# A change to a kernel

A Trainium2 kernel in Tile for eight cores. Each change is traced through the code before it is run; then its result is given, and at the end why.

## The reference

~~~python
import numpy as np
import jax
import jax.numpy as jnp
def _softmax(x, axis=-1):
    return jax.nn.softmax(x, axis=axis)
def _gelu(x):
    return jax.nn.gelu(x, approximate=True)
def _silu(x):
    return jax.nn.silu(x)
def _sigmoid(x):
    return jax.nn.sigmoid(x)
def _layernorm(x, axis=-1, eps=1e-5):
    m = jnp.mean(x, axis=axis, keepdims=True)
    v = jnp.var(x, axis=axis, keepdims=True)
    return (x - m) / jnp.sqrt(v + eps)
def _scatter_add(tgt, idx, src, axis=0):
    return tgt.at[idx].add(src)
def _segment_sum(src, seg, n):
    return jax.ops.segment_sum(src, seg, n)
kernel_name = 'mk_conv_seq_d1_conv_nhwc512_e2e14b'
def setup_float32(seed: int = 0):
    np.random.seed(seed)
    _w = jnp.asarray
    def _rec_inputs():
        import jax
        import jax.numpy as jnp
        _gk = jax.random.key(0)
        x = 7.22e-05 + 1 * jax.random.normal(jax.random.fold_in(_gk, 1), (16, 32, 32, 512), jnp.float32)
        return x
    x = _rec_inputs()
    def _L0_conv_setup():
        import jax, jax.numpy as jnp
        import numpy as np
        GROUPS = 32
        EPS = 0.001
        def group_norm(x, gamma, beta):
            B, H, W, C = x.shape
            g = GROUPS
            xg = x.reshape(B, H, W, g, C // g)
            mean = jnp.mean(xg, axis=(1, 2, 4), keepdims=True)
            var = jnp.var(xg, axis=(1, 2, 4), keepdims=True)
            xn = (xg - mean) * jax.lax.rsqrt(var + EPS)
            xn = xn.reshape(B, H, W, C)
            return xn * gamma + beta
        key = jax.random.key(0)
        ks = jax.random.split(key, 8)
        B, H, W, C = (16, 32, 32, 512)
        s = C ** (-0.5)
        return {'x': jax.random.normal(ks[0], (B, H, W, C), jnp.float32), 'gamma': jnp.ones((C,), jnp.float32), 'beta': jnp.zeros((C,), jnp.float32), 'wq': jax.random.normal(ks[1], (C, C), jnp.float32) * s, 'bq': jnp.zeros((C,), jnp.float32), 'wk': jax.random.normal(ks[2], (C, C), jnp.float32) * s, 'bk': jnp.zeros((C,), jnp.float32), 'wv': jax.random.normal(ks[3], (C, C), jnp.float32) * s, 'bv': jnp.zeros((C,), jnp.float32), 'wp': jax.random.normal(ks[4], (C, C), jnp.float32) * s, 'bp': jnp.zeros((C,), jnp.float32), 'index': 0}
    _L0_conv_all = _L0_conv_setup()
    _L0_conv_in = {k: v for k, v in _L0_conv_all.items() if k in ('gamma', 'beta', 'wq', 'bq', 'wk', 'bk', 'wv', 'bv', 'wp', 'bp', )}
    del _L0_conv_all
    return {
        "x": x,
        "L0_conv_gamma": _L0_conv_in["gamma"],
        "L0_conv_beta": _L0_conv_in["beta"],
        "L0_conv_wq": _L0_conv_in["wq"],
        "L0_conv_bq": _L0_conv_in["bq"],
        "L0_conv_wk": _L0_conv_in["wk"],
        "L0_conv_bk": _L0_conv_in["bk"],
        "L0_conv_wv": _L0_conv_in["wv"],
        "L0_conv_bv": _L0_conv_in["bv"],
        "L0_conv_wp": _L0_conv_in["wp"],
        "L0_conv_bp": _L0_conv_in["bp"],
    }
def reference_float32(x, L0_conv_gamma, L0_conv_beta, L0_conv_wq, L0_conv_bq, L0_conv_wk, L0_conv_bk, L0_conv_wv, L0_conv_bv, L0_conv_wp, L0_conv_bp):
    import jax
    import jax.numpy as jnp
    def _L0_conv_ref(x, gamma, beta, wq, bq, wk, bk, wv, bv, wp, bp, index):
        import jax, jax.numpy as jnp
        import numpy as np
        GROUPS = 32
        EPS = 0.001
        def group_norm(x, gamma, beta):
            B, H, W, C = x.shape
            g = GROUPS
            xg = x.reshape(B, H, W, g, C // g)
            mean = jnp.mean(xg, axis=(1, 2, 4), keepdims=True)
            var = jnp.var(xg, axis=(1, 2, 4), keepdims=True)
            xn = (xg - mean) * jax.lax.rsqrt(var + EPS)
            xn = xn.reshape(B, H, W, C)
            return xn * gamma + beta
        B, H, W, C = x.shape
        N = H * W
        residual = x
        xn = group_norm(x, gamma, beta)
        xf = xn.reshape(B, N, C)
        q = xf @ wq + bq
        k = xf @ wk + bk
        v = xf @ wv + bv
        scores = jnp.einsum('bnc,bmc->bnm', q, k) * C ** (-0.5)
        attn = jax.nn.softmax(scores, axis=-1)
        out = jnp.einsum('bnm,bmc->bnc', attn, v)
        out = out @ wp + bp
        return out.reshape(B, H, W, C) + residual
    def _gn(v, G=32, eps=1e-5):
        B_, H_, W_, C_ = v.shape
        g = v.reshape(B_, H_, W_, G, C_ // G)
        m = jnp.mean(g, axis=(1, 2, 4), keepdims=True)
        s = jnp.var(g, axis=(1, 2, 4), keepdims=True)
        return ((g - m) / jnp.sqrt(s + eps)).reshape(v.shape)
    def _ln_c(v, eps=1e-6):
        m = jnp.mean(v, axis=-1, keepdims=True)
        s = jnp.var(v, axis=-1, keepdims=True)
        return (v - m) / jnp.sqrt(s + eps)
    def _ln_t(v, eps=1e-5):
        m = jnp.mean(v, axis=-1, keepdims=True)
        s = jnp.var(v, axis=-1, keepdims=True)
        return (v - m) / jnp.sqrt(s + eps)
    def _to_tokens(v):
        B_, H_, W_, C_ = v.shape
        return v.reshape(B_, H_ * W_, C_)
    def _from_tokens(t, like):
        return t.reshape(like.shape)
    x = _L0_conv_ref(x, L0_conv_gamma, L0_conv_beta, L0_conv_wq, L0_conv_bq, L0_conv_wk, L0_conv_bk, L0_conv_wv, L0_conv_bv, L0_conv_wp, L0_conv_bp, 0)
    return x
_drawn_inputs = setup_float32
def setup_float32(seed=0):
    import zlib
    import numpy as np
    out = dict(_drawn_inputs(seed))
    spreads = {'L0_conv_gamma': (1.0, 0.2),
     'L0_conv_beta': (0.0, 0.1),
     'L0_conv_bq': (0.0, 0.8),
     'L0_conv_bk': (0.0, 0.8),
     'L0_conv_bv': (0.0, 0.1),
     'L0_conv_bp': (0.0, 0.1)}
    factors = {}
    for name, (base, spread) in spreads.items():
        noise = np.random.default_rng([zlib.crc32(name.encode()), seed]).standard_normal(out[name].shape)
        drawn = base * np.exp(spread * noise) if base else spread * noise
        out[name] = jnp.asarray(drawn.astype(out[name].dtype))
    for name, factor in factors.items():
        out[name] = (out[name] * factor).astype(out[name].dtype)
    return out
def setup_inputs():
    return {k: jnp.asarray(v).astype(jnp.bfloat16) for k, v in setup_float32(0).items()}
def reference(**inputs):
    out = reference_float32(**{k: v.astype(jnp.float32) for k, v in inputs.items()})
    return jax.tree.map(lambda v: v.astype(jnp.bfloat16), out)
~~~

## The kernel

This version passes the check below.

~~~python
import numpy as np
import concourse.bass as bass
import concourse.tile as tile
from concourse import mybir
from concourse.libnrt import (
    PhysicalAddress,
    get_dma_mask_from_physical,
    logical_to_physical_core_id,
)
BF = mybir.dt.bfloat16
F32 = mybir.dt.float32
ACTF = mybir.ActivationFunctionType
OP = mybir.AluOpType
N_CORES = 8
NB = 2
N = 1024
C = 512
KT = 4
NT = 8
EPS = 0.001
def input_shard_spec():
    return {"x": (("core_a", "core_b", "hbm"), None, None, None)}
def kernel(tc, ins, outs):
    nc = tc.nc
    x = ins["x"].rearrange("b h w c -> b (h w) c")
    out = outs[0].rearrange("b h w c -> b (h w) c")
    PE = nc.tensor
    V = nc.vector
    S = nc.scalar
    G = nc.gpsimd
    with (
        tc.tile_pool(name="const", bufs=1) as cp,
        tc.tile_pool(name="big", bufs=1) as bp,
        tc.tile_pool(name="recv", bufs=1) as rp,
        tc.tile_pool(name="work", bufs=2) as wp_,
        tc.tile_pool(name="small", bufs=4) as sp,
        tc.tile_pool(name="psA", bufs=3, space=bass.MemoryType.PSUM) as psA,
        tc.tile_pool(name="psT", bufs=2, space=bass.MemoryType.PSUM) as psT,
        tc.tile_pool(name="psO", bufs=2, space=bass.MemoryType.PSUM) as psO,
        tc.tile_pool(name="psS", bufs=1, space=bass.MemoryType.PSUM) as psS,
        tc.tile_pool(name="wstage", bufs=1) as ws,
    ):
        ident_d = nc.inline_tensor(np.eye(128, dtype=np.float32), name="ident_c")
        grp = np.kron(np.eye(8), np.full((16, 16), 1.0 / 16)).astype(np.float32)
        grp_d = nc.inline_tensor(grp, name="grp_c")
        ident_f = cp.tile([128, 128], F32, name="ident_f")
        ident = cp.tile([128, 128], BF, name="ident")
        grpm = cp.tile([128, 128], F32, name="grpm")
        nc.scalar.dma_start(ident_f[:], ident_d[:])
        nc.scalar.dma_start(grpm[:], grp_d[:])
        V.tensor_copy(ident[:], ident_f[:])
        ones_f = cp.tile([128, 1], F32, name="ones_f")
        V.memset(ones_f[:], 1.0)
        negh = cp.tile([128, 1], F32, name="negh")
        V.memset(negh[:], -0.5)
        x_sb = [bp.tile([128, NT, C], BF, name=f"x_sb{b}") for b in range(NB)]
        def load_x(b):
            src = x[b].rearrange("(p j) c -> p j c", j=NT)
            for h in range(2):
                nc.sync.dma_start(x_sb[b][:, 4 * h : 4 * h + 4], src[:, 4 * h : 4 * h + 4])
        load_x(0)
        raw = {}
        for w in ("wq", "wk", "wv", "wp"):
            raw[w] = ws.tile([128, KT, C], BF, name=f"raw_{w}")
            nc.scalar.dma_start(
                raw[w][:], ins[f"L0_conv_{w}"].rearrange("(k p) d -> p k d", p=128)
            )
        vecs = {}
        for v in ("gamma", "beta", "bq", "bv"):
            vecs[v] = cp.tile([128, KT], BF, name=f"vec_{v}")
            nc.gpsimd.dma_start(
                vecs[v][:], ins[f"L0_conv_{v}"].rearrange("(k p) -> p k", p=128)
            )
        bp_b = cp.tile([128, C], BF, name="bp_b")
        nc.gpsimd.dma_start(
            bp_b[:], ins["L0_conv_bp"].rearrange("(o c) -> o c", o=1).broadcast_to([128, C])
        )
        load_x(1)
        gam_f = cp.tile([128, KT], F32, name="gam_f")
        bet_f = cp.tile([128, KT], F32, name="bet_f")
        V.tensor_copy(gam_f[:], vecs["gamma"][:])
        V.tensor_copy(bet_f[:], vecs["beta"][:])
        xnT = [bp.tile([128, KT, N], BF, name=f"xnT{b}") for b in range(NB)]
        def norm(b):
            for ct in range(KT):
                pt = psT.tile([128, N], BF, name="pt")
                for j in range(NT):
                    PE.transpose(
                        pt[:, j * 128 : (j + 1) * 128],
                        x_sb[b][:, j, ct * 128 : (ct + 1) * 128],
                        ident[:],
                    )
                st = sp.tile([128, 2, 6], F32, name="st")
                for h in range(2):
                    V.bn_stats(st[:, h], pt[:, h * 512 : (h + 1) * 512])
                mv = sp.tile([128, 2], F32, name="mv")
                V.bn_aggr(mv[:], st[:])
                me = sp.tile([128, 2], F32, name="me")
                V.tensor_copy(me[:, 0:1], mv[:, 0:1])
                V.scalar_tensor_tensor(
                    me[:, 1:2], mv[:, 0:1], mv[:, 0:1], mv[:, 1:2], OP.mult, OP.add
                )
                pg = psS.tile([128, 2], F32, name="pg")
                PE.matmul(pg[:], grpm[:], me[:], start=True, stop=True)
                gm = sp.tile([128, 2], F32, name="gm")
                V.tensor_copy(gm[:], pg[:])
                nv = sp.tile([128, 1], F32, name="nv")
                V.scalar_tensor_tensor(
                    nv[:], gm[:, 0:1], gm[:, 0:1], gm[:, 1:2], OP.mult, OP.subtract
                )
                ve = sp.tile([128, 1], F32, name="ve")
                V.tensor_scalar(ve[:], nv[:], -1.0, EPS, OP.mult, OP.add)
                rs = sp.tile([128, 1], F32, name="rs")
                G.tensor_tensor(rs[:], ve[:], negh[:], OP.pow)
                sc = sp.tile([128, 1], F32, name="sc")
                V.tensor_tensor(sc[:], rs[:], gam_f[:, ct : ct + 1], OP.mult)
                nb = sp.tile([128, 1], F32, name="nb")
                V.tensor_tensor(nb[:], gm[:, 0:1], sc[:], OP.mult)
                V.tensor_tensor(nb[:], bet_f[:, ct : ct + 1], nb[:], OP.subtract)
                V.tensor_scalar(xnT[b][:, ct], pt[:], sc[:], nb[:], OP.mult, OP.add)
        norm(0)
        wT = {}
        for w in ("wk", "wq", "wv"):
            wT[w] = ws.tile([128, KT, C], BF, name=f"T_{w}")
            for dt_ in range(KT):
                pt = psA.tile([128, C], BF, name="pa")
                for ct in range(KT):
                    PE.transpose(
                        pt[:, ct * 128 : (ct + 1) * 128],
                        raw[w][:, ct, dt_ * 128 : (dt_ + 1) * 128],
                        ident[:],
                    )
                S.copy(wT[w][:, dt_], pt[:])
        A = cp.tile([128, KT, C], BF, name="A")
        M = cp.tile([128, KT, C], BF, name="M")
        for dst, l, r in ((A, wT["wq"], wT["wk"]), (M, wT["wv"], raw["wp"])):
            for ct in range(KT):
                pa = psA.tile([128, C], F32, name="pa")
                for k in range(KT):
                    PE.matmul(
                        pa[:], l[:, k, ct * 128 : (ct + 1) * 128], r[:, k],
                        start=(k == 0), stop=(k == KT - 1),
                    )
                S.copy(dst[:, ct], pa[:])
        u = cp.tile([128, KT], F32, name="u")
        pu = psS.tile([128, KT], F32, name="pg")
        for ct in range(KT):
            for k in range(KT):
                PE.matmul(
                    pu[:, ct : ct + 1], wT["wk"][:, k, ct * 128 : (ct + 1) * 128],
                    vecs["bq"][:, k : k + 1], start=(k == 0), stop=(k == KT - 1),
                )
        V.tensor_copy(u[:], pu[:])
        bvb = ws.tile([128, KT, 128], BF, name="bvb")
        for k in range(KT):
            V.tensor_copy(bvb[:, k], vecs["bv"][:, k : k + 1].broadcast_to([128, 128]))
        pc = psA.tile([128, C], F32, name="pa")
        for k in range(KT):
            PE.matmul(pc[:], bvb[:, k], raw["wp"][:, k], start=(k == 0), stop=(k == KT - 1))
        crow = cp.tile([128, C], F32, name="crow")
        V.tensor_tensor(crow[:], pc[:], bp_b[:], OP.add)
        norm(1)
        groups = [list(range(N_CORES))]
        CH = 2
        NCH = NT // CH
        recv = [rp.tile([128, N_CORES - 1, CH, C], BF, name=f"recv{i}") for i in range(NCH)]
        scale = float(C) ** -0.5
        def project(b):
            tT = wp_.tile([128, KT, N], BF, name="tT", bufs=1)
            for ct in range(KT):
                for h in range(2):
                    pa = psA.tile([128, 512], F32, name="pa")
                    for k in range(KT):
                        PE.matmul(
                            pa[:], A[:, k, ct * 128 : (ct + 1) * 128],
                            xnT[b][:, k, h * 512 : (h + 1) * 512],
                            start=(k == 0), stop=(k == KT - 1),
                        )
                    S.activation(
                        tT[:, ct, h * 512 : (h + 1) * 512], pa[:], ACTF.Identity,
                        bias=u[:, ct : ct + 1],
                    )
            vv = wp_.tile([128, NT, C], BF, name="vv", bufs=1)
            for m in range(NT):
                pa = psA.tile([128, 512], F32, name="pa")
                for k in range(KT):
                    PE.matmul(
                        pa[:], xnT[b][:, k, m * 128 : (m + 1) * 128], M[:, k],
                        start=(k == 0), stop=(k == KT - 1),
                    )
                V.tensor_tensor(vv[:, m], pa[:], crow[:], OP.add)
            return tT, vv
        def scores(b, blk, tT):
            PT = wp_.tile([128, NT, 512], BF, name="PT")
            acc = wp_.tile([128, 512], F32, name="acc")
            for m in range(NT):
                pa = psA.tile([128, 512], F32, name="pa")
                for k in range(KT):
                    PE.matmul(
                        pa[:], xnT[b][:, k, m * 128 : (m + 1) * 128],
                        tT[:, k, blk * 512 : (blk + 1) * 512],
                        start=(k == 0), stop=(k == KT - 1),
                    )
                S.activation(PT[:, m], pa[:], ACTF.Exp, scale=scale)
                if m == 1:
                    V.tensor_tensor(acc[:], PT[:, 0], PT[:, 1], OP.add)
                elif m > 1:
                    V.tensor_tensor(acc[:], acc[:], PT[:, m], OP.add)
            pl = psS.tile([128, 4], F32, name="pg")
            for i in range(4):
                PE.matmul(
                    pl[:, i : i + 1], acc[:, i * 128 : (i + 1) * 128], ones_f[:],
                    start=True, stop=True,
                )
            rl = sp.tile([128, 4], F32, name="rl")
            V.reciprocal(rl[:], pl[:])
            return PT, rl
        def pv(b, blk, PT, rl, vv, send):
            for i in range(4):
                j = blk * 4 + i
                if j % CH == 0:
                    stage = wp_.tile([128, CH, C], BF, name="stage")
                po = psO.tile([128, C], F32, name="po")
                for m in range(NT):
                    PE.matmul(
                        po[:], PT[:, m, i * 128 : (i + 1) * 128], vv[:, m],
                        start=(m == 0), stop=(m == NT - 1),
                    )
                V.scalar_tensor_tensor(
                    stage[:, j % CH], po[:], rl[:, i : i + 1], x_sb[b][:, j],
                    OP.mult, OP.add,
                )
                if j % CH == CH - 1:
                    send(j // CH, stage)
        out_v = out.rearrange("(r b) (p j) c -> b p r j c", b=NB, j=NT)
        for b in range(NB):
            tT, vv = project(b)
            with tc.collective(
                replica_groups=groups, shared_outs=[r[:] for r in recv], sems=NCH, alternate_barrier_sems=True,
            ) as cc:
                def send(ch, stage):
                    js = slice(ch * CH, (ch + 1) * CH)
                    for arm in tc.SwitchCoreId(
                        [mybir.EngineType.Pool, mybir.EngineType.SP], n=512
                    ):
                        rank = arm.logical % N_CORES
                        base = arm.logical - rank
                        root = PhysicalAddress.from_phys(
                            logical_to_physical_core_id(base, arm.node_id_4, trn_type="TRN2")
                        )
                        if rank == 0:
                            inc = 0
                            for r in range(1, N_CORES):
                                src = logical_to_physical_core_id(
                                    base + r, arm.node_id_4, trn_type="TRN2"
                                )
                                inc += get_dma_mask_from_physical(src, root.phys).bit_count()
                            nc.sync.dma_start(out_v[b, :, 0, js], stage[:])
                            cc.wait_entry_barrier(synchronizes=[])
                            cc.wait_inc(cc.sems[ch], inc, acquire=[recv[ch][:]])
                            nc.sync.dma_start(out_v[b, :, 1:, js], recv[ch][:])
                        else:
                            mask = get_dma_mask_from_physical(arm.pa.phys, root.phys)
                            cc.remote_dma(
                                recv[ch][:, rank - 1], stage[:], remote_sem=cc.sems[ch],
                                pid=root.pnc, routing_id=root.rid, dma_engine_mask=mask,
                            )
                for blk in range(2):
                    PT, rl = scores(b, blk, tT)
                    pv(b, blk, PT, rl, vv, send)
~~~

## The check

Each version is built for the chip and then run in the instruction-level simulator with its race detector on. The run must end, and the outputs must be finite and agree with the reference within bounds. A version can fail by a data race, a semaphore race, a deadlock, NaN or inf, wrong values, a read of memory that it has not written, or a refusal by the build. The simulator fills memory that was never written with NaN and refuses most reads of bytes that still belong to an earlier tile. Tile gives a tile its slot at its first write; tiles of one tag take their slots in the order in which the code first writes them, while other ready work may be reordered; a deadlock over slots is found when the kernel is built.

## Change 1, to the kernel above

~~~diff
--- before.py
+++ after.py
@@ -1,3 +1,4 @@
+import ml_dtypes
 import numpy as np
 import concourse.bass as bass
 import concourse.tile as tile
@@ -11,6 +12,7 @@
 F32 = mybir.dt.float32
 ACTF = mybir.ActivationFunctionType
 OP = mybir.AluOpType
+ENG = mybir.EngineType
 N_CORES = 8
 NB = 2
 N = 1024
@@ -18,187 +20,244 @@
 KT = 4
 NT = 8
 EPS = 0.001
+QB = 256
+NQ = N // QB
+HC = C // 2
+PW = HC // 2 + 2
 def input_shard_spec():
-    return {"x": (("core_a", "core_b", "hbm"), None, None, None)}
+    row4 = (("core_a", "core_b"), None)
+    return {
+        "x": (("core_a", "core_b", "hbm"), None, None, None),
+        "L0_conv_wq": row4,
+        "L0_conv_wv": row4,
+        "L0_conv_wk": ("hbm", None),
+        "L0_conv_wp": (None, "hbm"),
+        "L0_conv_bp": ("hbm",),
+    }
 def kernel(tc, ins, outs):
     nc = tc.nc
     x = ins["x"].rearrange("b h w c -> b (h w) c")
     out = outs[0].rearrange("b h w c -> b (h w) c")
+    out_v = out.rearrange("(r b) (p j) c -> b p r j c", b=NB, j=NT)
     PE = nc.tensor
     V = nc.vector
     S = nc.scalar
     G = nc.gpsimd
+    groups = [list(range(N_CORES))]
+    scale = float(C) ** -0.5
     with (
         tc.tile_pool(name="const", bufs=1) as cp,
         tc.tile_pool(name="big", bufs=1) as bp,
         tc.tile_pool(name="recv", bufs=1) as rp,
-        tc.tile_pool(name="work", bufs=2) as wp_,
-        tc.tile_pool(name="small", bufs=4) as sp,
+        tc.tile_pool(name="work", bufs=2) as wk_,
+        tc.tile_pool(name="small", bufs=2) as sp,
         tc.tile_pool(name="psA", bufs=3, space=bass.MemoryType.PSUM) as psA,
         tc.tile_pool(name="psT", bufs=2, space=bass.MemoryType.PSUM) as psT,
         tc.tile_pool(name="psO", bufs=2, space=bass.MemoryType.PSUM) as psO,
         tc.tile_pool(name="psS", bufs=1, space=bass.MemoryType.PSUM) as psS,
-        tc.tile_pool(name="wstage", bufs=1) as ws,
+        tc.manual_schedule(engines={ENG.PE}),
     ):
-        ident_d = nc.inline_tensor(np.eye(128, dtype=np.float32), name="ident_c")
-        grp = np.kron(np.eye(8), np.full((16, 16), 1.0 / 16)).astype(np.float32)
-        grp_d = nc.inline_tensor(grp, name="grp_c")
+        ident = cp.tile([128, 128], BF, name="ident")
         ident_f = cp.tile([128, 128], F32, name="ident_f")
-        ident = cp.tile([128, 128], BF, name="ident")
         grpm = cp.tile([128, 128], F32, name="grpm")
-        nc.scalar.dma_start(ident_f[:], ident_d[:])
-        nc.scalar.dma_start(grpm[:], grp_d[:])
-        V.tensor_copy(ident[:], ident_f[:])
+        ident_d = nc.inline_tensor(np.eye(128).astype(ml_dtypes.bfloat16), name="ident_c")
+        identf_d = nc.inline_tensor(np.eye(128, dtype=np.float32), name="identf_c")
+        grp_d = nc.inline_tensor(
+            np.kron(np.eye(8), np.full((16, 16), 1.0 / 16)).astype(np.float32), name="grp_c"
+        )
+        wq_sh = cp.tile([128, C], BF, name="wq_sh")
+        wk_sh = cp.tile([128, 2, C], BF, name="wk_sh")
+        wv_sh = cp.tile([128, C], BF, name="wv_sh")
+        wp_sh = cp.tile([128, KT, HC], BF, name="wp_sh")
+        x_sb = [bp.tile([128, NT, C], BF, name=f"x_sb{b}") for b in range(NB)]
+        x_src = [x[b].rearrange("(p j) c -> p j c", j=NT) for b in range(NB)]
+        nc.scalar.dma_start(ident[:], ident_d[:])
+        nc.sync.dma_start(wk_sh[:], ins["L0_conv_wk"].rearrange("(i p) d -> p i d", p=128))
+        nc.sync.dma_start(wq_sh[:], ins["L0_conv_wq"][:, :])
+        for q in range(4):
+            nc.sync.dma_start(x_sb[0][:, 2 * q : 2 * q + 2], x_src[0][:, 2 * q : 2 * q + 2])
+        nc.sync.dma_start(wv_sh[:], ins["L0_conv_wv"][:, :])
+        nc.sync.dma_start(wp_sh[:], ins["L0_conv_wp"].rearrange("(k p) d -> p k d", p=128))
+        for q in range(2):
+            nc.sync.dma_start(x_sb[1][:, 4 * q : 4 * q + 4], x_src[1][:, 4 * q : 4 * q + 4])
+        vecs = {}
+        for v, n in (("bq", KT), ("gamma", KT), ("beta", KT), ("bv", KT), ("bp", 2)):
+            vecs[v] = cp.tile([128, n], BF, name=f"vec_{v}")
+        nc.gpsimd.dma_start(vecs["bq"][:], ins["L0_conv_bq"].rearrange("(k p) -> p k", p=128))
+        nc.gpsimd.dma_start(grpm[:], grp_d[:])
+        for v in ("gamma", "beta", "bv", "bp"):
+            nc.gpsimd.dma_start(vecs[v][:], ins[f"L0_conv_{v}"].rearrange("(k p) -> p k", p=128))
+        nc.scalar.dma_start(ident_f[:], identf_d[:])
         ones_f = cp.tile([128, 1], F32, name="ones_f")
         V.memset(ones_f[:], 1.0)
-        negh = cp.tile([128, 1], F32, name="negh")
+        ones_b = cp.tile([128, 1], BF, name="ones_b")
+        V.memset(ones_b[:], 1.0)
+        negh = cp.tile([128, KT], F32, name="negh")
         V.memset(negh[:], -0.5)
-        x_sb = [bp.tile([128, NT, C], BF, name=f"x_sb{b}") for b in range(NB)]
-        def load_x(b):
-            src = x[b].rearrange("(p j) c -> p j c", j=NT)
-            for h in range(2):
-                nc.sync.dma_start(x_sb[b][:, 4 * h : 4 * h + 4], src[:, 4 * h : 4 * h + 4])
-        load_x(0)
-        raw = {}
-        for w in ("wq", "wk", "wv", "wp"):
-            raw[w] = ws.tile([128, KT, C], BF, name=f"raw_{w}")
-            nc.scalar.dma_start(
-                raw[w][:], ins[f"L0_conv_{w}"].rearrange("(k p) d -> p k d", p=128)
-            )
-        vecs = {}
-        for v in ("gamma", "beta", "bq", "bv"):
-            vecs[v] = cp.tile([128, KT], BF, name=f"vec_{v}")
-            nc.gpsimd.dma_start(
-                vecs[v][:], ins[f"L0_conv_{v}"].rearrange("(k p) -> p k", p=128)
-            )
-        bp_b = cp.tile([128, C], BF, name="bp_b")
-        nc.gpsimd.dma_start(
-            bp_b[:], ins["L0_conv_bp"].rearrange("(o c) -> o c", o=1).broadcast_to([128, C])
-        )
-        load_x(1)
+        payA = cp.tile([128, PW], F32, name="payA")
+        payM = cp.tile([128, PW], F32, name="payM")
+        GA32 = cp.tile([128, N_CORES, PW], F32, name="GA")
+        GM32 = cp.tile([128, N_CORES, PW], F32, name="GM")
+        GA = GA32[:].rearrange("p r w -> p (r w)").bitcast(BF).rearrange("p (r w) -> p r w", r=N_CORES)
+        GM = GM32[:].rearrange("p r w -> p (r w)").bitcast(BF).rearrange("p (r w) -> p r w", r=N_CORES)
+        wqT = cp.tile([128, KT, 128], BF, name="wqT")
+        wkT = cp.tile([128, KT, HC], BF, name="wkT")
+        wvT = cp.tile([128, KT, 128], BF, name="wvT")
+        def tr128(dst, src):
+            pt = psA.tile([128, KT, 128], BF, name="pa")
+            for k in range(KT):
+                PE.transpose(pt[:, k], src[:, k * 128 : (k + 1) * 128], ident[:])
+            S.copy(dst, pt[:])
+        def product(pay, lT, r):
+            pa = psA.tile([128, HC], F32, name="pa")
+            for k in range(KT):
+                PE.matmul(pa[:], lT[:, k], r[:, k], start=(k == 0), stop=(k == KT - 1))
+            V.tensor_copy(pay[:, : HC // 2].bitcast(BF), pa[:])
+        def vec_product(w, v):
+            pu = psS.tile([128, 2], F32, name="pg")
+            for i in range(2):
+                for k in range(KT):
+                    PE.matmul(
+                        pu[:, i : i + 1], w[:, k, i * 128 : (i + 1) * 128],
+                        v[:, k : k + 1], start=(k == 0), stop=(k == KT - 1),
+                    )
+            return pu
+        for i in range(2):
+            tr128(wkT[:, :, i * 128 : (i + 1) * 128], wk_sh[:, i])
+        tr128(wqT[:], wq_sh[:])
+        product(payA, wqT, wkT)
+        pu = vec_product(wkT, vecs["bq"])
+        V.tensor_copy(payA[:, HC // 2 :], pu[:])
+        xT = [bp.tile([128, KT, N], BF, name=f"xT{b}") for b in range(NB)]
+        xnT = [bp.tile([128, KT, N], BF, name=f"xnT{b}") for b in range(NB)]
+        def transpose_x(b, q):
+            pt = psT.tile([128, KT, 2, 128], BF, name="pt")
+            for jj in range(2):
+                for ct in range(KT):
+                    PE.transpose(
+                        pt[:, ct, jj], x_sb[b][:, 2 * q + jj, ct * 128 : (ct + 1) * 128], ident[:]
+                    )
+            S.copy(
+                xT[b][:, :, q * 256 : (q + 1) * 256],
+                pt[:].rearrange("p k j n -> p k (j n)"),
+            )
+        gram = psO.tile([128, KT, 128], F32, name="po")
+        sums = psO.tile([128, KT], F32, name="po")
+        for q in range(4):
+            transpose_x(0, q)
+            for j in (2 * q, 2 * q + 1):
+                for ct in range(KT):
+                    blk = x_sb[0][:, j, ct * 128 : (ct + 1) * 128]
+                    PE.matmul(gram[:, ct], blk, blk, start=(j == 0 and ct == 0),
+                              stop=(j == NT - 1), skip_group_check=True)
+                    PE.matmul(sums[:, ct : ct + 1], blk, ones_b[:],
+                              start=(j == 0 and ct == 0), stop=(j == NT - 1),
+                              skip_group_check=True)
+        me0 = sp.tile([128, 2, KT], F32, name="me")
+        junk = sp.tile([128, 128], F32, name="junk", bufs=1)
+        for ct in range(KT):
+            V.scalar_tensor_tensor(
+                junk[:], gram[:, ct], 1.0 / N, ident_f[:], OP.mult, OP.mult,
+                accum_out=me0[:, 1, ct : ct + 1],
+            )
+        V.tensor_scalar(me0[:, 0], sums[:], 1.0 / N, None, OP.mult)
         gam_f = cp.tile([128, KT], F32, name="gam_f")
         bet_f = cp.tile([128, KT], F32, name="bet_f")
+        def finish_norm(b, me):
+            pg = psS.tile([128, 2, KT], F32, name="pg")
+            PE.matmul(pg[:], grpm[:], me[:], start=True, stop=True)
+            gm = sp.tile([128, 2, KT], F32, name="gm")
+            V.tensor_copy(gm[:], pg[:])
+            m2 = sp.tile([128, KT], F32, name="m2")
+            V.tensor_tensor(m2[:], gm[:, 0], gm[:, 0], OP.mult)
+            ve = sp.tile([128, KT], F32, name="ve")
+            V.scalar_tensor_tensor(ve[:], gm[:, 1], EPS, m2[:], OP.add, OP.subtract)
+            rs = sp.tile([128, KT], F32, name="rs")
+            G.tensor_tensor(rs[:], ve[:], negh[:], OP.pow)
+            sc = sp.tile([128, KT], F32, name="sc")
+            V.tensor_tensor(sc[:], rs[:], gam_f[:], OP.mult)
+            nb = sp.tile([128, KT], F32, name="nb")
+            V.tensor_tensor(nb[:], gm[:, 0], sc[:], OP.mult)
+            V.tensor_tensor(nb[:], bet_f[:], nb[:], OP.subtract)
+            for ct in range(KT):
+                V.tensor_scalar(
+                    xnT[b][:, ct], xT[b][:, ct], sc[:, ct : ct + 1], nb[:, ct : ct + 1],
+                    OP.mult, OP.add,
+                )
         V.tensor_copy(gam_f[:], vecs["gamma"][:])
         V.tensor_copy(bet_f[:], vecs["beta"][:])
-        xnT = [bp.tile([128, KT, N], BF, name=f"xnT{b}") for b in range(NB)]
-        def norm(b):
+        finish_norm(0, me0)
+        tr128(wvT[:], wv_sh[:])
+        product(payM, wvT, wp_sh)
+        pc = vec_product(wp_sh, vecs["bv"])
+        bp_f = cp.tile([128, 2], F32, name="bp_f")
+        V.tensor_copy(bp_f[:], vecs["bp"][:])
+        V.tensor_tensor(payM[:, HC // 2 :], pc[:], bp_f[:], OP.add)
+        with tc.collective(
+            replica_groups=groups, shared_outs=[GA32[:], GM32[:]], sems=2,
+            alternate_barrier_sems=True,
+        ) as cc:
+            incA = cc.remote_dma_broadcast_einops(
+                GA32[:], payA[:], remote_sem=cc.sems[0], repeat="R p f -> S p R f"
+            )
+            incM = cc.remote_dma_broadcast_einops(
+                GM32[:], payM[:], remote_sem=cc.sems[1], repeat="R p f -> S p R f"
+            )
+            cc.wait_inc(cc.sems[0], incA, acquire=[GA32[:]])
+            cc.wait_inc(cc.sems[1], incM, acquire=[GM32[:]])
+        for q in range(4):
+            transpose_x(1, q)
+        crow = cp.tile([128, C], F32, name="crow")
+        def make_crow():
+            cb = cp.tile([128, KT, 128], F32, name="cb")
+            pcr = psA.tile([128, C], F32, name="pa")
             for ct in range(KT):
-                pt = psT.tile([128, N], BF, name="pt")
-                for j in range(NT):
-                    PE.transpose(
-                        pt[:, j * 128 : (j + 1) * 128],
-                        x_sb[b][:, j, ct * 128 : (ct + 1) * 128],
-                        ident[:],
-                    )
-                st = sp.tile([128, 2, 6], F32, name="st")
-                for h in range(2):
-                    V.bn_stats(st[:, h], pt[:, h * 512 : (h + 1) * 512])
-                mv = sp.tile([128, 2], F32, name="mv")
-                V.bn_aggr(mv[:], st[:])
-                me = sp.tile([128, 2], F32, name="me")
-                V.tensor_copy(me[:, 0:1], mv[:, 0:1])
-                V.scalar_tensor_tensor(
-                    me[:, 1:2], mv[:, 0:1], mv[:, 0:1], mv[:, 1:2], OP.mult, OP.add
-                )
-                pg = psS.tile([128, 2], F32, name="pg")
-                PE.matmul(pg[:], grpm[:], me[:], start=True, stop=True)
-                gm = sp.tile([128, 2], F32, name="gm")
-                V.tensor_copy(gm[:], pg[:])
-                nv = sp.tile([128, 1], F32, name="nv")
-                V.scalar_tensor_tensor(
-                    nv[:], gm[:, 0:1], gm[:, 0:1], gm[:, 1:2], OP.mult, OP.subtract
-                )
-                ve = sp.tile([128, 1], F32, name="ve")
-                V.tensor_scalar(ve[:], nv[:], -1.0, EPS, OP.mult, OP.add)
-                rs = sp.tile([128, 1], F32, name="rs")
-                G.tensor_tensor(rs[:], ve[:], negh[:], OP.pow)
-                sc = sp.tile([128, 1], F32, name="sc")
-                V.tensor_tensor(sc[:], rs[:], gam_f[:, ct : ct + 1], OP.mult)
-                nb = sp.tile([128, 1], F32, name="nb")
-                V.tensor_tensor(nb[:], gm[:, 0:1], sc[:], OP.mult)
-                V.tensor_tensor(nb[:], bet_f[:, ct : ct + 1], nb[:], OP.subtract)
-                V.tensor_scalar(xnT[b][:, ct], pt[:], sc[:], nb[:], OP.mult, OP.add)
-        norm(0)
-        wT = {}
-        for w in ("wk", "wq", "wv"):
-            wT[w] = ws.tile([128, KT, C], BF, name=f"T_{w}")
-            for dt_ in range(KT):
-                pt = psA.tile([128, C], BF, name="pa")
+                src = GM32[:, ct // 2, HC // 2 + ct % 2 : HC // 2 + ct % 2 + 1]
+                V.tensor_copy(cb[:, ct], src.broadcast_to([128, 128]))
+            for ct in range(KT):
+                PE.matmul(pcr[:, ct * 128 : (ct + 1) * 128], cb[:, ct], ident_f[:],
+                          start=True, stop=True)
+            V.tensor_copy(crow[:], pcr[:])
+        def project_t(b):
+            tT = wk_.tile([128, KT, N], BF, name="tT")
+            for h in range(2):
                 for ct in range(KT):
-                    PE.transpose(
-                        pt[:, ct * 128 : (ct + 1) * 128],
-                        raw[w][:, ct, dt_ * 128 : (dt_ + 1) * 128],
-                        ident[:],
-                    )
-                S.copy(wT[w][:, dt_], pt[:])
-        A = cp.tile([128, KT, C], BF, name="A")
-        M = cp.tile([128, KT, C], BF, name="M")
-        for dst, l, r in ((A, wT["wq"], wT["wk"]), (M, wT["wv"], raw["wp"])):
-            for ct in range(KT):
-                pa = psA.tile([128, C], F32, name="pa")
-                for k in range(KT):
-                    PE.matmul(
-                        pa[:], l[:, k, ct * 128 : (ct + 1) * 128], r[:, k],
-                        start=(k == 0), stop=(k == KT - 1),
-                    )
-                S.copy(dst[:, ct], pa[:])
-        u = cp.tile([128, KT], F32, name="u")
-        pu = psS.tile([128, KT], F32, name="pg")
-        for ct in range(KT):
-            for k in range(KT):
-                PE.matmul(
-                    pu[:, ct : ct + 1], wT["wk"][:, k, ct * 128 : (ct + 1) * 128],
-                    vecs["bq"][:, k : k + 1], start=(k == 0), stop=(k == KT - 1),
-                )
-        V.tensor_copy(u[:], pu[:])
-        bvb = ws.tile([128, KT, 128], BF, name="bvb")
-        for k in range(KT):
-            V.tensor_copy(bvb[:, k], vecs["bv"][:, k : k + 1].broadcast_to([128, 128]))
-        pc = psA.tile([128, C], F32, name="pa")
-        for k in range(KT):
-            PE.matmul(pc[:], bvb[:, k], raw["wp"][:, k], start=(k == 0), stop=(k == KT - 1))
-        crow = cp.tile([128, C], F32, name="crow")
-        V.tensor_tensor(crow[:], pc[:], bp_b[:], OP.add)
-        norm(1)
-        groups = [list(range(N_CORES))]
-        CH = 2
-        NCH = NT // CH
-        recv = [rp.tile([128, N_CORES - 1, CH, C], BF, name=f"recv{i}") for i in range(NCH)]
-        scale = float(C) ** -0.5
-        def project(b):
-            tT = wp_.tile([128, KT, N], BF, name="tT", bufs=1)
-            for ct in range(KT):
-                for h in range(2):
                     pa = psA.tile([128, 512], F32, name="pa")
                     for k in range(KT):
                         PE.matmul(
-                            pa[:], A[:, k, ct * 128 : (ct + 1) * 128],
+                            pa[:], GA[:, 2 * k + ct // 2, (ct % 2) * 128 : (ct % 2) * 128 + 128],
                             xnT[b][:, k, h * 512 : (h + 1) * 512],
                             start=(k == 0), stop=(k == KT - 1),
                         )
+                    u = GA32[:, ct // 2, HC // 2 + ct % 2 : HC // 2 + ct % 2 + 1]
                     S.activation(
-                        tT[:, ct, h * 512 : (h + 1) * 512], pa[:], ACTF.Identity,
-                        bias=u[:, ct : ct + 1],
-                    )
-            vv = wp_.tile([128, NT, C], BF, name="vv", bufs=1)
+                        tT[:, ct, h * 512 : (h + 1) * 512], pa[:], ACTF.Identity, bias=u
+                    )
+            return tT
+        def project_v(b):
+            vv = wk_.tile([128, NT, C], BF, name="vv")
             for m in range(NT):
                 pa = psA.tile([128, 512], F32, name="pa")
                 for k in range(KT):
                     PE.matmul(
-                        pa[:], xnT[b][:, k, m * 128 : (m + 1) * 128], M[:, k],
+                        pa[:].rearrange("p (h c) -> p h c", h=2),
+                        xnT[b][:, k, m * 128 : (m + 1) * 128],
+                        GM[:, 2 * k : 2 * k + 2, :HC],
                         start=(k == 0), stop=(k == KT - 1),
                     )
                 V.tensor_tensor(vv[:, m], pa[:], crow[:], OP.add)
-            return tT, vv
-        def scores(b, blk, tT):
-            PT = wp_.tile([128, NT, 512], BF, name="PT")
-            acc = wp_.tile([128, 512], F32, name="acc")
+            return vv
+        l_all = cp.tile([128, NB * NT], F32, name="l_all")
+        rl = cp.tile([128, NB * NT], F32, name="rl")
+        def scores(b, q, tT):
+            PT = wk_.tile([128, NT, QB], BF, name="PT", bufs=3)
+            acc = wk_.tile([128, QB], F32, name="acc")
             for m in range(NT):
-                pa = psA.tile([128, 512], F32, name="pa")
+                pa = psA.tile([128, QB], F32, name="pa")
                 for k in range(KT):
                     PE.matmul(
                         pa[:], xnT[b][:, k, m * 128 : (m + 1) * 128],
-                        tT[:, k, blk * 512 : (blk + 1) * 512],
+                        tT[:, k, q * QB : (q + 1) * QB],
                         start=(k == 0), stop=(k == KT - 1),
                     )
                 S.activation(PT[:, m], pa[:], ACTF.Exp, scale=scale)
@@ -206,65 +265,121 @@
                     V.tensor_tensor(acc[:], PT[:, 0], PT[:, 1], OP.add)
                 elif m > 1:
                     V.tensor_tensor(acc[:], acc[:], PT[:, m], OP.add)
-            pl = psS.tile([128, 4], F32, name="pg")
-            for i in range(4):
+            return PT, acc
+        stages = {}
+        def pv(b, q, i, PT, acc, vv, send, ch):
+            j = q * 2 + i
+            js, n = ch
+            if i == 0:
+                pl = psS.tile([128, 2], F32, name="pg")
+                for ii in range(2):
+                    PE.matmul(
+                        pl[:, ii : ii + 1], acc[:, ii * 128 : (ii + 1) * 128], ones_f[:],
+                        start=True, stop=True,
+                    )
+                V.tensor_copy(l_all[:, b * NT + j : b * NT + j + 2], pl[:])
+                V.reciprocal(
+                    rl[:, b * NT + j : b * NT + j + 2], l_all[:, b * NT + j : b * NT + j + 2]
+                )
+            if j == js:
+                stages["t"] = wk_.tile([128, 2, C], BF, name="stage", bufs=3)
+            stage = stages["t"]
+            po = psO.tile([128, C], F32, name="po")
+            for m in range(NT):
                 PE.matmul(
-                    pl[:, i : i + 1], acc[:, i * 128 : (i + 1) * 128], ones_f[:],
-                    start=True, stop=True,
+                    po[:], PT[:, m, i * 128 : (i + 1) * 128], vv[:, m],
+                    start=(m == 0), stop=(m == NT - 1),
                 )
-            rl = sp.tile([128, 4], F32, name="rl")
-            V.reciprocal(rl[:], pl[:])
-            return PT, rl
-        def pv(b, blk, PT, rl, vv, send):
-            for i in range(4):
-                j = blk * 4 + i
-                if j % CH == 0:
-                    stage = wp_.tile([128, CH, C], BF, name="stage")
-                po = psO.tile([128, C], F32, name="po")
-                for m in range(NT):
-                    PE.matmul(
-                        po[:], PT[:, m, i * 128 : (i + 1) * 128], vv[:, m],
-                        start=(m == 0), stop=(m == NT - 1),
-                    )
-                V.scalar_tensor_tensor(
-                    stage[:, j % CH], po[:], rl[:, i : i + 1], x_sb[b][:, j],
-                    OP.mult, OP.add,
-                )
-                if j % CH == CH - 1:
-                    send(j // CH, stage)
-        out_v = out.rearrange("(r b) (p j) c -> b p r j c", b=NB, j=NT)
+            V.scalar_tensor_tensor(
+                stage[:, j - js], po[:], rl[:, b * NT + j : b * NT + j + 1], x_sb[b][:, j],
+                OP.mult, OP.add,
+            )
+            if j == js + n - 1:
+                send(js, n, stage)
+        recv = [rp.tile([128, N_CORES - 1, 2, C], BF, name=f"recv{i}") for i in range(NT // 2)]
+        def sender(cc, b, slot_of):
+            def send(js, n, stage):
+                ch = slot_of[js]
+                dst = recv[js // 2]
+                lo = js % 2
+                for arm in tc.SwitchCoreId([ENG.Pool, ENG.SP], n=512):
+                    rank = arm.logical % N_CORES
+                    base = arm.logical - rank
+                    root = PhysicalAddress.from_phys(
+                        logical_to_physical_core_id(base, arm.node_id_4, trn_type="TRN2")
+                    )
+                    if rank == 0:
+                        inc = 0
+                        for r in range(1, N_CORES):
+                            src = logical_to_physical_core_id(
+                                base + r, arm.node_id_4, trn_type="TRN2"
+                            )
+                            inc += get_dma_mask_from_physical(src, root.phys).bit_count()
+                        nc.sync.dma_start(out_v[b, :, 0, js : js + n], stage[:, :n])
+                        cc.wait_entry_barrier(synchronizes=[])
+                        cc.wait_inc(cc.sems[ch], inc, acquire=[dst[:, :, lo : lo + n]])
+                        nc.sync.dma_start(out_v[b, :, 1:, js : js + n], dst[:, :, lo : lo + n])
+                    else:
+                        mask = get_dma_mask_from_physical(arm.pa.phys, root.phys)
+                        cc.remote_dma(
+                            dst[:, rank - 1, lo : lo + n], stage[:, :n], remote_sem=cc.sems[ch],
+                            pid=root.pnc, routing_id=root.rid, dma_engine_mask=mask,
+                        )
+            return send
+        def chunks(b):
+            sizes = [2, 2, 2, 2] if b == 0 else [2, 2, 2, 1, 1]
+            starts = np.cumsum([0] + sizes[:-1]).tolist()
+            return {j: (s, n) for s, n in zip(starts, sizes) for j in range(s, s + n)}, {
+                s: i for i, s in enumerate(starts)
+            }
+        tT = {0: project_t(0)}
+        blocks = {}
+        def sc(b, q):
+            blocks[b, q] = scores(b, q, tT[b])
+        sc(0, 0)
+        make_crow()
+        vv = {0: project_v(0)}
+        me1 = sp.tile([128, 2, KT], F32, name="me")
+        for ct in range(KT):
+            st = sp.tile([128, 2, 6], F32, name="st")
+            for h in range(2):
+                V.bn_stats(st[:, h], xT[1][:, ct, h * 512 : (h + 1) * 512])
+            mv = sp.tile([128, 2], F32, name="mv")
+            V.bn_aggr(mv[:], st[:])
+            V.tensor_copy(me1[:, 0, ct : ct + 1], mv[:, 0:1])
+            V.scalar_tensor_tensor(
+                me1[:, 1, ct : ct + 1], mv[:, 0:1], mv[:, 0:1], mv[:, 1:2], OP.mult, OP.add
+            )
         for b in range(NB):
-            tT, vv = project(b)
+            ch_of, slot_of = chunks(b)
             with tc.collective(
-                replica_groups=groups, shared_outs=[r[:] for r in recv], sems=NCH, alternate_barrier_sems=True,
+                replica_groups=groups, shared_outs=[r[:] for r in recv], sems=len(slot_of),
+                alternate_barrier_sems=True,
             ) as cc:
-                def send(ch, stage):
-                    js = slice(ch * CH, (ch + 1) * CH)
-                    for arm in tc.SwitchCoreId(
-                        [mybir.EngineType.Pool, mybir.EngineType.SP], n=512
-                    ):
-                        rank = arm.logical % N_CORES
-                        base = arm.logical - rank
-                        root = PhysicalAddress.from_phys(
-                            logical_to_physical_core_id(base, arm.node_id_4, trn_type="TRN2")
-                        )
-                        if rank == 0:
-                            inc = 0
-                            for r in range(1, N_CORES):
-                                src = logical_to_physical_core_id(
-                                    base + r, arm.node_id_4, trn_type="TRN2"
-                                )
-                                inc += get_dma_mask_from_physical(src, root.phys).bit_count()
-                            nc.sync.dma_start(out_v[b, :, 0, js], stage[:])
-                            cc.wait_entry_barrier(synchronizes=[])
-                            cc.wait_inc(cc.sems[ch], inc, acquire=[recv[ch][:]])
-                            nc.sync.dma_start(out_v[b, :, 1:, js], recv[ch][:])
-                        else:
-                            mask = get_dma_mask_from_physical(arm.pa.phys, root.phys)
-                            cc.remote_dma(
-                                recv[ch][:, rank - 1], stage[:], remote_sem=cc.sems[ch],
-                                pid=root.pnc, routing_id=root.rid, dma_engine_mask=mask,
-                            )
-                for blk in range(2):
-                    PT, rl = scores(b, blk, tT)
-                    pv(b, blk, PT, rl, vv, send)
+                send = sender(cc, b, slot_of)
+                def out_tile(q, i):
+                    PT, acc = blocks[b, q]
+                    pv(b, q, i, PT, acc, vv[b], send, ch_of[2 * q + i])
+                sc(b, 1)
+                out_tile(0, 0)
+                out_tile(0, 1)
+                sc(b, 2)
+                if b == 0:
+                    finish_norm(1, me1)
+                out_tile(1, 0)
+                out_tile(1, 1)
+                if b == 0:
+                    sc(b, 3)
+                    out_tile(2, 0)
+                    out_tile(2, 1)
+                    tT[1] = project_t(1)
+                    out_tile(3, 0)
+                    out_tile(3, 1)
+                    sc(1, 0)
+                    vv[1] = project_v(1)
+                else:
+                    out_tile(2, 0)
+                    sc(b, 3)
+                    out_tile(2, 1)
+                    out_tile(3, 0)
+                    out_tile(3, 1)
~~~

### Trace

1. The diff, hunk by hunk.
   - Header: `ml_dtypes`, `ENG`, `QB=256`, `HC=256`, `PW=130`; `wq`, `wv`, `wk`, `wp`, `bp` become sharded inputs.
   - Pools: `work` renamed `wk_`, `small` drops to 2 slots, `wstage` goes, and PE gets `manual_schedule`.
   - Loads: weight shards, x in pieces, `ident` as BF, `ident_f`, vectors, `negh` [128,4].
   - Weight products go into `payA`/`payM`; `GA32`/`GM32` receive them.
   - `transpose_x`, `gram`/`sums` in tag `po`, `me0`, `finish_norm`.
   - A new collective with 2 semaphores.
   - `make_crow`, `project_t`, `project_v`, `scores` over 256 queries, `pv` per output tile.
   - `sender`/`chunks`, with 4 and then 5 semaphores, `recv[3]` split at b=1; a hand-interleaved main order.

2. Shards. x and `out_v`'s `(r b)` fix rank r as (core_a, core_b) major, hbm minor. The shapes demand `wq` 128 rows for k=r//2 and `wk` 256 rows for h=r%2. `product(payA, wqT, wkT)` contracts d over four blocks: A[block k, half h]. The reader takes `GA[:, 2 * k + ct // 2, (ct % 2) * 128 ...]`. For k=3, ct=2 that is slot 7, columns 0:128: rows 384:512, columns 256:384 of A. This is the block needed.

3. Payload layout. A row has 130 fp32 words, the first 128 holding 256 bf16 and the last two fp32 vectors. `GA` is the bf16 view with row 260, so slot 7 begins at bf16 1820, fp32 word 910 = 7*130. The two views agree. `u` for ct=3 is word 128+1 of slot 1, and `vec_product` on rank 1 puts wk rows 256+128+p into column 1. That is c'=384+p. A bf16 pair viewed as fp32 takes its exponent from a finite bf16, so no NaN appears by reinterpretation.

4. M and crow. `wvT` against `wp_sh` gives M[block k, half h]; `GM[:, 2 * k : 2 * k + 2, :HC]` reads both halves, 512 columns, into one bank. `payM[:, HC // 2 :]` adds `bp_f` (256-entry shard, two columns). In `make_crow`, `cb[p,ct,m]` is constant in m, and against `ident_f` yields crow[n] in each output row. Four complete one-matmul groups share a bank; a later start clears only bits, which the Trainium skill's PSUM page says leaves data alone.

5. Does `gram` lose sums by sharing a bank? It is 4*128 fp32 = 2048 bytes, one bank. At j=0, ct=0, start clears the bank's bits and overwrites columns 0:128. ct=1 has start False with clear bits, so it overwrites and sets; the same for ct=2 and 3. At j=1 all bits are set and all four add; at j=7 they add the last time. `sums` is the second `po` slot, hence another bank, and follows the same pattern in four columns. The PSUM page names exactly this idiom for disjoint columns: `first_mm` only on the first matmul in the bank. No bits are lost.

6. Statistics. The diagonal of `gram` is the sum of squares over 1024 tokens; multiplication by 1/1024 and `ident_f`, summed into `me0[:, 1, ct]`, gives E[x²]. The default accumulation operation is not printed; a sum is the apparent one. One PSUM tensor input per Vector instruction is within the rule. `finish_norm` forms E+EPS-m², then pow -0.5 on GpSimd, all in SBUF. Batch 1 uses `bn_stats` on `xT[1]` in 512-element halves and mean²+var, the same quantities.

7. Token order. `transpose_x` puts j=2q+jj at columns q*256+jj*128. Query block q covers j=2q and 2q+1, and `pv` takes `PT[:, m, i * 128 ...]` for j=2q+i with `x_sb[b][:, j]`. For q=3, i=1: j=7, columns 896:1024. Keys and `vv[:, m]` use the same order. `rl` column b*8+j is written as a pair at i=0 before its two reads.

8. PSUM space and slots. 3+2+2+1 = 8 banks. With PE in written order, can a slot wait on a later PE instruction? `po`: gram and sums are both finished and read by Vector before the first `pv`. `pg`: pu, pg, pc, pl each have a Vector reader and no later PE dependency before release. `pa`: each tile is drained by Scalar or Vector; `pcr` needs `cb`, from received data only. No such wait is found.

9. SBUF slots. `acc` has 2: blocks (0,0) and (0,1) fill them; out_tile(0,0) reads the first before sc(0,2) takes it; out_tile(1,0) precedes sc(0,3). Later sc(1,0) follows out_tile(2,0), sc(1,1) follows out_tile(3,0), and sc(1,3) follows out_tile(1,0) of batch 1. `PT` has 3: at b=1, sc(1,3) needs the slot of (1,0), already finished. `tT` and `vv` have one slot per batch. `me` holds me0 and me1. `stage` has 3 and is released by its send. Large terms: x_sb, xT and xnT 48 KiB, recv 56, tT and vv 32, PT 12, about 20 more with weights and gathers; far below 208.

10. Weight collective. Each core issues two broadcasts, each with its own semaphore and a wait by the returned increment, acquiring all of `GA32` or `GM32`. Readers come after in code and are tracked through the acquire. `payA` is fully written: words 0:128 by `product`, 128:130 by the `pu` copy; `payM` likewise. The expansion of the broadcast is not printed.

11. Could three collectives meet on alternate barrier semaphores? The third reuses the first's set. A core sends in the second only after the entry barrier, and completion of the first requires data from all eight. How the barrier is counted is not printed; the lines show no skipped entry, since every arm either sends or calls `wait_entry_barrier`.

12. Split chunks. For b=1, starts are 0,2,4,6,7, semaphores 0 to 4. js=6 uses `recv[3]` lo=0, n=1; js=7 uses lo=1 with semaphore 4. Remote writes and acquires name the same slices, so the two halves share neither bytes nor semaphore. New stages are made at j=6 and j=7, each writing `stage[:, 0]` and sending `stage[:, :1]`.

13. Pool order. The pow of `finish_norm(1)` follows the send of chunk 0 in code. Even if rank 0's Pool waits for that chunk, peers produce it from batch 0 and the gathered weight products, needing nothing from rank 0 beyond its barrier entry and its two broadcasts of the weight collective, which come earlier in code. No cycle forms.

14. Forecast: the riskiest new access is the accumulation of `gram` and `sums` with one start per bank, closed by `start=(j == 0 and ct == 0)`. The remaining doubt lies in the unprinted collective and accumulator internals. No fault follows from the printed lines, so a pass is expected.

Verdict before the run: it passes the check (chance of passing: 76 in 100).

### Result

The version passed the check.

## Why change 1 passed

A near version produced NaN or inf:

~~~text
concourse.bass_interp.WorkerFailure: Worker process crashed during simulation: 2 (exit code 1)
Worker 2 raised bass_rust.NonfiniteError: payM_162 has 2 nan elements, 0.006009615384615385%
~~~

From that version to this one (the hunks that bear on the fault; 4 others are left out):

~~~diff
--- before.py
+++ after.py
@@ -95,8 +95,10 @@
         negh = cp.tile([128, KT], F32, name="negh")
         V.memset(negh[:], -0.5)
-        payA = cp.tile([128, PAY], BF, name="payA")
-        payM = cp.tile([128, PAY], BF, name="payM")
-        GA = cp.tile([128, N_CORES, PAY], BF, name="GA")
-        GM = cp.tile([128, N_CORES, PAY], BF, name="GM")
+        payA = cp.tile([128, PW], F32, name="payA")
+        payM = cp.tile([128, PW], F32, name="payM")
+        GA32 = cp.tile([128, N_CORES, PW], F32, name="GA")
+        GM32 = cp.tile([128, N_CORES, PW], F32, name="GM")
+        GA = GA32[:].rearrange("p r w -> p (r w)").bitcast(BF).rearrange("p (r w) -> p r w", r=N_CORES)
+        GM = GM32[:].rearrange("p r w -> p (r w)").bitcast(BF).rearrange("p (r w) -> p r w", r=N_CORES)
         wqT = cp.tile([128, KT, 128], BF, name="wqT")
         wkT = cp.tile([128, KT, HC], BF, name="wkT")
@@ -111,5 +113,5 @@
             for k in range(KT):
                 PE.matmul(pa[:], lT[:, k], r[:, k], start=(k == 0), stop=(k == KT - 1))
-            V.tensor_copy(pay[:, :HC], pa[:])
+            V.tensor_copy(pay[:, : HC // 2].bitcast(BF), pa[:])
         def vec_product(w, v):
             pu = psS.tile([128, 2], F32, name="pg")
@@ -191,17 +193,17 @@
         bp_f = cp.tile([128, 2], F32, name="bp_f")
         V.tensor_copy(bp_f[:], vecs["bp"][:])
-        V.tensor_tensor(payM[:, HC:].bitcast(F32), pc[:], bp_f[:], OP.add)
+        V.tensor_tensor(payM[:, HC // 2 :], pc[:], bp_f[:], OP.add)
         with tc.collective(
-            replica_groups=groups, shared_outs=[GA[:], GM[:]], sems=2,
+            replica_groups=groups, shared_outs=[GA32[:], GM32[:]], sems=2,
             alternate_barrier_sems=True,
         ) as cc:
             incA = cc.remote_dma_broadcast_einops(
-                GA[:], payA[:], remote_sem=cc.sems[0], repeat="R p f -> S p R f"
+                GA32[:], payA[:], remote_sem=cc.sems[0], repeat="R p f -> S p R f"
             )
             incM = cc.remote_dma_broadcast_einops(
-                GM[:], payM[:], remote_sem=cc.sems[1], repeat="R p f -> S p R f"
-            )
-            cc.wait_inc(cc.sems[0], incA, acquire=[GA[:]])
-            cc.wait_inc(cc.sems[1], incM, acquire=[GM[:]])
+                GM32[:], payM[:], remote_sem=cc.sems[1], repeat="R p f -> S p R f"
+            )
+            cc.wait_inc(cc.sems[0], incA, acquire=[GA32[:]])
+            cc.wait_inc(cc.sems[1], incM, acquire=[GM32[:]])
         for q in range(4):
             transpose_x(1, q)
~~~

The easiest break is the mixed payload: 256 bf16 products and two fp32 vector values share one tile row. The near version declared it `payM = cp.tile([128, PAY], BF, name="payM")` with PAY 260, and wrote the vector through `payM[:, HC:].bitcast(F32)`. Its message counts "payM_162 has 2 nan elements, 0.006009615384615385%". 2 of 128*260 = 33280 elements is exactly that share, so the scan went by the bf16 elements of the view `payM[:]`, which the broadcast reads without a bitcast. Likely the two are low halves of fp32 sums: those are arbitrary mantissa bits, and such a 16-bit pattern can have an all-ones exponent. The message does not name the columns.

In the passing version `payM = cp.tile([128, PW], F32, name="payM")` makes the vector words true fp32. The products go in through `pay[:, : HC // 2].bitcast(BF)`. Read as fp32, each pair takes its exponent from its upper bf16, and a finite upper bf16 gives a finite fp32. `GA32` and `GM32` are declared the same way, and the matmuls read only the first 256 bf16 of each slot through the `GA` and `GM` views.

The rule, that each operand is scanned in the dtype of the view through which it is read, is the simulator's, and the message agrees with it. The bytes laid out are the same in both versions. What the near version would do on a chip was not run.

The trace in hindsight. The forecast was right. Step 3 decided it: "A bf16 pair viewed as fp32 takes its exponent from a finite bf16", which is what separates the two versions. Step 14 ranked the `gram` and `sums` accumulation as riskier; the near run points to the payload instead.

Step 9 is false in "about 20 more with weights and gathers": gathers 8320 bytes, weights and their transposes 10240, `crow` and `cb` 4096, `stage` 6144, `acc` 2048 and smaller tiles come to about 33 KiB. With 148 KiB that is about 181, still under 208.

Steps 6, 10 and 11 rested on left-out lines: the accumulate default, the broadcast's expansion and the barrier's counting. The pass settles them for the simulator only.

To carry over. When a change packs bf16 and fp32 data into one tile, check that every element read is finite in the dtype of the view through which it is read: bf16 pairs with a finite upper half are safe in an fp32 view, while the low halves of fp32 values in a bf16 view can read as NaN.
